# A change to a kernel

A Trainium2 kernel in raw Bass. Each change is traced through the code before it is run; then its result is given, and at the end why.

## The inputs

From the reference program:

~~~python
kernel_name = 'mk_adj_resnorm_d1_adj_r2_861b0e'
_drawn_inputs = setup_inputs
def setup_inputs(seed: int=0):
    np.random.seed(seed)
    _w = jnp.asarray
    def _rec_inputs():
        import jax
        import jax.numpy as jnp
        _gk = jax.random.key(seed)
        x = 7.22e-05 + 1 * jax.random.normal(jax.random.fold_in(_gk, 1), (64, 128, 256), jnp.float32)
        _a = jax.random.bernoulli(jax.random.fold_in(_gk, 2), 0.0625, (64, 128, 128))
        _a = jnp.logical_or(_a, jnp.swapaxes(_a, -1, -2))
        _a = jnp.logical_or(_a, jnp.eye(128, dtype=bool))
        _af = _a.astype(jnp.float32)
        _af = _af * jax.random.uniform(jax.random.fold_in(_gk, 3), (64, 128, 128), jnp.float32, 0.05, 1)
        adj = _af
        return (x, adj)
    x, adj = _rec_inputs()
    def _L0_gnn_setup():
        import jax, jax.numpy as jnp
        import numpy as np
        EPS_LN = 1e-05
        def hypergraph_conv(x, adj, W, b):
            N, C, _ = adj.shape
            H = (adj != 0).astype(x.dtype)
            w = adj.reshape(N, -1)[:, :C]
            xw = jnp.einsum('ncd,hd->nch', x, W)
            Dn = jnp.einsum('nce,ne->nc', H, w)
            Dn = jnp.where(Dn > 0, 1.0 / Dn, 0.0)
            Be = H.sum(axis=1)
            Be = jnp.where(Be > 0, 1.0 / Be, 0.0)
            m = Be[:, :, None] * jnp.einsum('nce,nch->neh', H, xw)
            out = Dn[:, :, None] * jnp.einsum('nce,neh->nch', H, m)
            return out + b
        def layer_norm(x, g, b):
            mu = jnp.mean(x, axis=-1, keepdims=True)
            var = jnp.var(x, axis=-1, keepdims=True)
            return (x - mu) * jax.lax.rsqrt(var + EPS_LN) * g + b
        key = jax.random.key(seed)
        ks = jax.random.split(key, 4)
        N, C, Din, Dh, Dout = (16, 512, 256, 512, 256)
        x = jax.random.normal(ks[0], (N, C, Din), dtype=jnp.float32)
        adj = jax.random.uniform(ks[1], (N, C, C), dtype=jnp.float32, minval=0.1, maxval=1.0)
        W1 = jax.random.normal(ks[2], (Dh, Din), dtype=jnp.float32) * (1.0 / np.sqrt(Din))
        b1 = jnp.zeros((Dh,), dtype=jnp.float32)
        gamma = jnp.ones((Dh,), dtype=jnp.float32)
        beta = jnp.zeros((Dh,), dtype=jnp.float32)
        W2 = jax.random.normal(ks[3], (Dout, Dh), dtype=jnp.float32) * (1.0 / np.sqrt(Dh))
        b2 = jnp.zeros((Dout,), dtype=jnp.float32)
        return {'x': x, 'adj': adj, 'W1': W1, 'b1': b1, 'gamma': gamma, 'beta': beta, 'W2': W2, 'b2': b2}
    _L0_gnn_all = _L0_gnn_setup()
    _L0_gnn_in = {k: v for k, v in _L0_gnn_all.items() if k in ('W1', 'b1', 'gamma', 'beta', 'W2', 'b2')}
    del _L0_gnn_all
    return {'x': x, 'adj': adj, 'L0_gnn_W1': _L0_gnn_in['W1'], 'L0_gnn_b1': _L0_gnn_in['b1'], 'L0_gnn_gamma': _L0_gnn_in['gamma'], 'L0_gnn_beta': _L0_gnn_in['beta'], 'L0_gnn_W2': _L0_gnn_in['W2'], 'L0_gnn_b2': _L0_gnn_in['b2']}
def setup_inputs(seed=0):
    import zlib
    import numpy as np
    out = dict(_drawn_inputs(seed))
    spreads = {'L0_gnn_b1': (0.0, 0.1),
     'L0_gnn_gamma': (1.0, 0.2),
     'L0_gnn_beta': (0.0, 0.1),
     'L0_gnn_b2': (0.0, 0.342)}
    factors = {}
    for name, (base, spread) in spreads.items():
        noise = np.random.default_rng([zlib.crc32(name.encode()), seed]).standard_normal(out[name].shape)
        drawn = base * np.exp(spread * noise) if base else spread * noise
        out[name] = jnp.asarray(drawn.astype(out[name].dtype))
    for name, factor in factors.items():
        out[name] = (out[name] * factor).astype(out[name].dtype)
    return out
~~~

## The kernel

This version passes the check below. Parts that the changes do not touch are left out, as marked.

~~~python
from contextlib import ExitStack
import concourse.bass as bass
from concourse import mybir
ALU = mybir.AluOpType
ACT = mybir.ActivationFunctionType
F32 = mybir.dt.float32
F32R = mybir.dt.float32r
BF16 = mybir.dt.bfloat16
P = 128
# ... lines 10 to 17 stand in the diff
    HID = W1.shape[0]
    DOUT = W2.shape[0]
    KD, KH = DIN // P, HID // P
    G = N // PER
    assert C == P and DIN == DOUT == 2 * P and HID == BANK and G >= 6
    W2COLS = DOUT + 2
# ... lines 24 to 27 left out
    with ExitStack() as ctx:
        def sb(name, shape, dt=F32):
            return ctx.enter_context(nc.sbuf_tensor(name, shape, dt))
        def sem(name):
            return ctx.enter_context(nc.semaphore(name))
        ident = sb("ident", [P, P])
# ... lines 34 to 39 stand in the diff
        w2_raw = sb("w2_raw", [P, KD, HID])
        vec_rows = sb("vec_rows", [KH, P])
        vec = sb("vec", [P, KH])
        w1_hi = sb("w1_hi", [P, KD, HID], F32R)
        w1_lo = sb("w1_lo", [P, KD, HID], F32R)
        gamma_b = sb("gamma_b", [P, HID])
        beta_b = sb("beta_b", [P, HID])
        w2_g = sb("w2_g", [P, KD, HID])
# ... lines 48 to 51 left out
        w2_hi = sb("w2_hi", [P, KH, W2COLS], F32R)
        w2_lo = sb("w2_lo", [P, KH, DOUT], F32R)
# ... lines 54 to 70 left out
        at_sb = sb("at_sb", [P, 3, PER, P])
# ... lines 72 to 74 left out
        r_hi = sb("r_hi", [P, 2, KH, PER * P], F32R)
        r_lo = sb("r_lo", [P, 2, KH, PER * P], F32R)
# ... lines 77 to 83 left out
        g_sb = sb("g_sb", [P, PER, DOUT])
# ... lines 85 to 92 left out
        bank_s = ctx.enter_context(nc.psum_tensor("bank_s", [P, 2, BANK], F32))
        bank_v = ctx.enter_context(nc.psum_tensor("bank_v", [P, 2, BANK], F32))
        bank_g = ctx.enter_context(nc.psum_tensor("bank_g", [P, PER, BANK], F32))
        bank_h, bank_q = bank_s[:, 0], bank_s[:, 1]
        bank_h_bf = bank_h.bitcast(BF16)
        s_parts = bank_s[:, :, 0:2 * HCOLS].rearrange("p b (n e) -> p b n e", n=2)
        last_z = [bank[:, 0:DOUT] for bank in (bank_v[:, 0], bank_v[:, 1], bank_h, bank_q)]
        MEAN = DOUT
        ON_PE = 3
# ... lines 102 to 108 stand in the diff
        first_adj, first_h, first_turned, first_ht = sem("first_adj"), sem("first_h"), sem("first_turned"), sem("first_ht")
        first_b, first_htb, first_s, first_d = sem("first_b"), sem("first_htb"), sem("first_s"), sem("first_d")
# ... lines 111 to 116 stand in the diff
        w2_high_in, gamma_in, beta_in = sem("w2_high_in"), sem("gamma_in"), sem("beta_in")
        w2_scaled, w2_step, w2_mean_ready = sem("w2_scaled"), sem("w2_step"), sem("w2_mean_ready")
        w2_centred, w2_turned, w2_hi_ready, w2_ready = sem("w2_centred"), sem("w2_turned"), sem("w2_hi_ready"), sem("w2_ready")
        beta_scaled, c2_step, c2_mean_ready = sem("beta_scaled"), sem("c2_step"), sem("c2_mean_ready")
        diag_ready, c2_made, c2_ready = sem("diag_ready"), sem("c2_made"), sem("c2_ready")
        h_ready, h_turned, ht_ready = sem("h_ready"), sem("h_turned"), sem("ht_ready")
        h_dma_turned = sem("h_dma_turned")
        d_stored, d_row_in = sem("d_stored"), [sem("d_row_even"), sem("d_row_odd")]
        b_step, b_ready, htb_ready, wcol_ready = sem("b_step"), sem("b_ready"), sem("htb_ready"), sem("wcol_ready")
        s_made, degree_step, d_ready = sem("s_made"), sem("degree_step"), sem("d_ready")
        a_ready, a_turned, at_ready = sem("a_ready"), sem("a_turned"), sem("at_ready")
        u_made, u_hi_ready, u_lo_ready = sem("u_made"), sem("u_hi_ready"), sem("u_lo_ready")
        v_made, relu_ready, sq_ready = sem("v_made"), sem("relu_ready"), sem("sq_ready")
        r_hi_ready, r_lo_ready, pairs_ready = sem("r_hi_ready"), sem("r_lo_ready"), sem("pairs_ready")
        q_ready, q_turned, q_summed = sem("q_ready"), sem("q_turned"), sem("q_summed")
        g_made, stat1_step, var1_ready, rstd1_ready = sem("g_made"), sem("stat1_step"), sem("var1_ready"), sem("rstd1_ready")
        g_ready, y_made, xb_ready, z_ready = sem("g_ready"), sem("y_made"), sem("xb_ready"), sem("z_ready")
        stats_ready, mean2_ready = sem("stats_ready"), sem("mean2_ready")
# ... lines 135 to 140 stand in the diff
            return slice(n * P, (n + 1) * P)
        def graphs(half):
            return slice(0, PER) if half is None else slice(half * (PER // 2), (half + 1) * (PER // 2))
        def each(half):
            return range(PER)[graphs(half)]
# ... lines 146 to 151 stand in the diff
        @block.sync
        def _(sp):
# ... lines 154 to 162 left out
            def turn_h(j):
                sp.wait_ge(h_ready, j + 1)
                if j > ON_PE:
                    sp.wait_ge(h_dma_turned, 16 * (j - ON_PE))
                if j >= ON_PE + 2:
                    sp.wait_ge(ht_ready, j - 1)
                sp.dma_start_transpose(turned_h[:, j % 2], h_sb[:, j % 2].rearrange("p n c -> p (n c)")).then_inc(
                    h_dma_turned, 16)
# ... lines 171 to 224 left out
        def _(pe):
            def turn_h(j):
                pe.wait_ge(h_ready, j + 1)
                if j == 1:
                    pe.wait_ge(at_ready, 1)
                elif j == 2:
                    pe.wait_ge(a_ready, 2)
                for n in range(PER):
                    mm = pe.transpose(bank_h_bf[:, graph(n)], h_sb[:, j % 2, n], ident_b[:, :])
                mm.then_inc(h_turned, 1)
            def make_s(j, half=None):
                if half != 1:
                    pe.wait_ge(htb_ready, j + 1)
                    pe.wait_ge(wcol_ready, j + 1)
                    pe.wait_ge(a_ready, min(j, ON_PE))
                    pe.wait_ge(at_ready, j)
                for n in each(half):
                    mm = pe.matmul(s_parts[:, n // 2, n % 2], ht_sb[:, j % 2, n], htb_sb[:, j % 2, n],
                                   start=True, stop=True)
                if half != 0:
                    mm.then_inc(s_made, 1)
            def turn_a(j):
                pe.wait_ge(a_ready, j + 1)
                for n in range(PER):
                    mm = pe.transpose(turned_a[:, graph(n)], a_sb[:, n], ident[:, :])
                mm.then_inc(a_turned, 1)
# ... lines 251 to 276 left out
            def make_g(i, n):
                if n == PER - 1:
                    pe.wait_ge(q_summed, 2 * i + 2)
                for k in range(KH):
# ... lines 281 to 284 left out
                    pe.matmul(bank_g[:, n, 0:DOUT], r_hi[:, i % 2, k, graph(n)], w2_lo[:, k], start=False, stop=False,
                              skip_group_check=True)
                for k in range(KH):
                    if n == 0:
                        pe.wait_ge(r_lo_ready, i * KH + (k + 1))
                    mm = pe.matmul(bank_g[:, n, 0:W2COLS], r_lo[:, i % 2, k, graph(n)], w2_hi[:, k], start=False,
                                   stop=(k == KH - 1))
                if n % 2:
                    mm.then_inc(g_made, 1)
# ... lines 294 to 309 stand in the diff
                pe.wait_ge(g_ready, i * 2)
                for n in range(PER):
                    mm = pe.transpose(turned_q[:, graph(n)], q_sb[:, graph(n)], ident[:, :])
                mm.then_inc(q_turned, 1)
            def make_y(i, half):
                pe.wait_ge(g_ready, i * 2 + (half + 1))
                if i < LAST - 2:
                    pe.wait_ge(relu_ready, (i + 1) * KH + 3 + half)
                elif i == LAST - 2:
                    pe.wait_ge(at_ready, G)
                else:
                    pe.wait_ge(z_ready, 2 * (i - 1) + half + 1)
                for n in each(half):
# ... lines 323 to 337 stand in the diff
                    mm = pe.transpose(bank_v[:, c, graph(k)], w1_raw[:, k, graph(c)], ident[:, :])
                mm.then_inc(w1_turned, 1)
            def turn_w2(c):
# ... lines 341 to 347 stand in the diff
                for n in each(half):
                    mm = pe.transpose(bank_g[:, 2 + half].bitcast(BF16)[:, graph(n)], h_sb[:, 0, n], ident_b[:, :])
                mm.then_inc(h_turned if half else first_turned, 1)
            def make_first_s(half):
                pe.wait_ge(htb_ready if half else first_htb, 1)
                pe.wait_ge(wcol_ready, 1)
                for n in each(half):
                    mm = pe.matmul(s_parts[:, half, n % 2], ht_sb[:, 0, n], htb_sb[:, 0, n], start=True, stop=True)
                mm.then_inc(s_made if half else first_s, 1)
            def turn_first_a(half):
                pe.wait_ge(a_ready if half else first_a, 1)
                for n in each(half):
                    mm = pe.transpose(bank_s[:, half, graph(n % 2)], a_sb[:, n], ident[:, :])
# ... lines 361 to 375 left out
            def make_first_v():
                def add(k, c, w, u, first=False, last=False):
                    return pe.matmul(bank_v[:, k], w[:, c, graph(k)], u[:, c], start=first, stop=last,
                                     skip_group_check=True)
# ... lines 380 to 388 left out
                for k in range(2):
                    add(k, 1, w1_hi, u_hi)
                    add(k, 1, w1_lo, u_hi)
                    pe.wait_ge(u_lo_ready, KD)
                    add(k, 1, w1_hi, u_lo, last=True).then_inc(v_made, 1)
            def make_c2():
                pe.wait_ge(diag_ready, KD)
                pe.wait_ge(at_ready, 2)
# ... lines 397 to 411 stand in the diff
            turn_first_a(0)
            turn_w1(1)
            pe.wait_ge(weights_in[0], 16)
            pe.transpose(bank_g[:, 1, 0:KH], vec_rows[:, :], ident[0:KH, 0:KH]).then_inc(vec_turned, 1)
            turn_first_a(1)
            make_first_u()
# ... lines 418 to 425 stand in the diff
            for i in range(G):
                if i == LAST:
                    add_last_xb(0)
                if i:
# ... lines 430 to 451 stand in the diff
                    make_y(i, 0)
                make_g(i, 3)
# ... lines 454 to 460 stand in the diff
                    turn_a(2)
                if i and i + 3 < G:
                    make_s(i + 3, 0)
                if i < LAST - 1:
                    make_y(i, 0)
                make_y(i, 1)
                if i + 3 < G:
# ... lines 468 to 485 stand in the diff
            def read_ht(j):
                if j < ON_PE:
                    act.wait_ge(h_turned, j + 1)
                else:
                    act.wait_ge(h_dma_turned, 16 * (j - ON_PE + 1))
                act.wait_ge(b_ready, j)
                if j >= 2:
                    act.wait_ge(s_made, j - 1)
                for n in range(PER):
                    source = bank_h_bf[:, graph(n)] if j < ON_PE else turned_h[:, j % 2, n]
                    ins = nc.scalar.activation(ht_sb[:, j % 2, n], source, ACT.Copy,
                                               accum_out=members[:, n:n + 1])
                ins.then_inc(ht_ready, 1)
            def make_htb(j):
                act.wait_ge(b_ready, j + 1)
                if j >= 2:
                    act.wait_ge(s_made, j - 1)
                for n in range(PER):
                    ins = nc.scalar.activation(htb_sb[:, j % 2, n, 0:P], ht_sb[:, j % 2, n], ACT.Copy,
                                               scale=binv[:, 1, n:n + 1])
                ins.then_inc(htb_ready, 1)
# ... lines 507 to 517 left out
            def split_u(j):
                for c in range(KD):
                    act.wait_ge(u_made, j * KD + (c + 1))
                    nc.scalar.activation(u_hi[:, c], (bank_v if j else bank_g)[:, c], ACT.Copy).then_inc(u_hi_ready, 1)
            def read_first_ht(half):
                act.wait_ge(h_turned if half else first_turned, 1)
                for n in each(half):
                    ins = nc.scalar.activation(ht_sb[:, 0, n], bank_g[:, 2 + half].bitcast(BF16)[:, graph(n)], ACT.Copy,
                                               accum_out=members[:, n:n + 1])
                ins.then_inc(ht_ready if half else first_ht, 1)
# ... lines 528 to 533 stand in the diff
                                     ACT.Copy).then_inc(at_ready if half else first_at, 1)
            def relu(i, k):
                act.wait_ge(v_made, i * KH + (k + 1))
                if i:
                    act.wait_ge(r_lo_ready, (i - 1) * KH + (k + 1))
                nc.scalar.activation(r_sb[:, k], bank_v[:, k % 2], ACT.Relu,
                                     bias=vec[:, k:k + 1]).then_inc(relu_ready, 1)
            def square(i, k):
                act.wait_ge(relu_ready, i * KH + (k + 1))
                if i:
# ... lines 544 to 550 stand in the diff
                if half:
# ... lines 552 to 557 stand in the diff
                    act.wait_ge(var1_ready, i * 2)
                for n in range(PER):
                    ins = nc.scalar.activation(scratch[:, n], turned_q[:, graph(n)], ACT.Copy, scale=1.0 / HID,
                                               accum_out=sum_sq[:, n:n + 1])
                    if n % 2:
                        ins.then_inc(q_summed, 1)
            def normalise_last():
                act.wait_ge(stored[1], landed(LAST - 2, 2))
                for part, graphs_done in enumerate((each(0), [2])):
                    act.wait_ge(last_shift2_ready, part + 1)
                    for n in graphs_done:
                        ins = nc.scalar.activation(z_sb[:, 1, n], last_z[n], ACT.Identity,
                                                   bias=last_shift2[:, n:n + 1], scale=rstd2[:, 1, n:n + 1])
                    ins.then_inc(last_out_ready[part], 1)
                act.wait_ge(last_out_ready[1], 1)
                act.dma_start(out_dram[:, LAST * PER + 2:LAST * PER + 3], z_sb[:, 1, 2:3]).then_inc(stored[1], 16)
            act.dma_start(edge_rows[:, :], adj[:, 0, :]).then_inc(edges_in, 16)
            act.dma_start(vec_rows[:, :], b1.rearrange("(k p) -> k p", p=P)).then_inc(weights_in[0], 16)
# ... lines 576 to 590 stand in the diff
            split_w1(1)
            split_u(0)
            read_ht(1)
            act.wait_ge(vec_ready, 1)
            relu(0, 0)
# ... lines 596 to 638 stand in the diff
                if i == 0:
                    read_at(2)
                square(i + 1, 3)
                if i:
                    normalise(i - 1, 1)
                if i + 2 < G:
                    split_u(i + 2)
        @block.vector
        def _(dve):
            def make_h(j):
                dve.wait_ge(adj_in[j % 3], landed(j, 3))
                if 2 <= j < ON_PE + 2:
                    dve.wait_ge(h_turned, j - 1)
                elif j >= ON_PE + 2:
                    dve.wait_ge(h_dma_turned, 16 * (j - 2 - ON_PE + 1))
                nc.vector.tensor_scalar(h_sb[:, j % 2], adj_sb[:, j % 3], 0.0, None,
                                        ALU.not_equal).then_inc(h_ready, 1)
# ... lines 656 to 668 left out
            def make_b(j):
                dve.wait_ge(ht_ready, j + 1)
                nc.vector.tensor_scalar(binv[:, 0], members[:, :], 1.0, None, ALU.max).then_inc(b_step, 1)
                dve.wait_ge(b_step, j + 1)
                dve.wait_ge(htb_ready, j)
                nc.vector.reciprocal(binv[:, 1], binv[:, 0]).then_inc(b_ready, 1)
# ... lines 675 to 702 left out
            def split_r(i, k):
                dve.wait_ge(r_hi_ready, i * KH + (k + 1))
                if i >= 2:
                    dve.wait_ge(g_made, (i - 1) * 2)
                nc.vector.tensor_tensor(r_lo[:, i % 2, k], r_sb[:, k], r_hi[:, i % 2, k].bitcast(F32),
                                        ALU.subtract).then_inc(r_lo_ready, 1)
# ... lines 709 to 717 left out
            def add_squares(i):
                for pair in range(2):
                    add_pair(i, pair)
                add_pairs(i)
            def make_z(i, half):
# ... lines 723 to 728 left out
                nc.vector.scalar_tensor_tensor(out=z_sb[:, i % 2, pair].rearrange("p n d -> p (n d)"),
                                               in0=xb_sb[:, i % 2, pair].rearrange("p n d -> p (n d)"),
                                               scalar=2.0, in1=y_bank(i, half), op0=ALU.mult,
                                               op1=ALU.add).then_inc(z_ready, 1)
            def take_stats2(i, half):
                dve.wait_ge(z_ready, i * 2 + (half + 1))
                for n in each(half):
# ... lines 736 to 744 stand in the diff
                    ins = nc.vector.bn_aggr(mv_sb[:, last, n], bn_sb[:, n])
                ins.then_inc(mean2_ready, 1)
                dve.wait_ge(mean2_ready, done + 1)
                nc.vector.tensor_scalar(mean2[:, last, part], mv_sb[:, last, part, 0], -1.0, None, ALU.mult)
                nc.vector.tensor_scalar(var2[:, last, part], mv_sb[:, last, part, 1], EPS, None,
                                        ALU.add).then_inc(var2_ready, 1)
            def centre_w2(c):
                dve.wait_ge(w2_scaled, c + 1)
                nc.vector.bn_stats(w2_bn[:, 0, c], w2_g[:, c]).then_inc(w2_step, 1)
                dve.wait_ge(w2_step, c + 1)
                nc.vector.bn_aggr(w2_mv[:, 0, c], w2_bn[:, 0, c]).then_inc(w2_mean_ready, 1)
# ... lines 756 to 765 stand in the diff
                dve.wait_ge(c2_step, c + 1)
                nc.vector.bn_aggr(w2_mv[:, 1, c], w2_bn[:, 1, c]).then_inc(c2_mean_ready, 1)
                dve.wait_ge(c2_mean_ready, c + 1)
                nc.vector.tensor_scalar(c2_diag[:, c], ident[:, :], w2_mv[:, 1, c, 0:1], float(HID), ALU.mult,
                                        ALU.mult).then_inc(diag_ready, 1)
            def read_c2():
                dve.wait_ge(c2_made, 1)
                nc.vector.tensor_copy(c2[:, :], bank_q[:, 0:DOUT]).then_inc(c2_ready, 1)
# ... lines 774 to 777 left out
            def make_first_htb(half):
                part = graphs(half)
# ... lines 780 to 798 left out
            def split_w1(c):
                dve.wait_ge(w1_hi_ready, c + 1)
                nc.vector.tensor_tensor(w1_lo[:, c], bank_v[:, c], w1_hi[:, c].bitcast(F32),
                                        ALU.subtract).then_inc(w1_ready, 1)
            def make_at(j, half):
# ... lines 804 to 807 left out
                ins = nc.vector.tensor_tensor(at_sb[:, j % 3, graphs(half)], s_parts[:, half, :, 0:P],
                                              d_row[:, j % 2].rearrange("p (c n) -> p n c", n=PER)[:, graphs(half)],
# ... lines 810 to 815 stand in the diff
            make_first_htb(1)
# ... lines 817 to 819 left out
            for n in each(1):
                ins = nc.vector.tensor_scalar(a_sb[:, n], s_parts[:, 1, n % 2, 0:P], dinv[:, 0, n:n + 1], None, ALU.mult)
            ins.then_inc(a_ready, 1)
            split_w1(0)
# ... lines 824 to 853 stand in the diff
                    take_stats2(i - 1, 0)
                    take_stats2(i - 1, 1)
# ... lines 856 to 862 stand in the diff
                if i == LAST - 1:
                    make_z(i, 0)
                    take_stats2(i, 0)
# ... lines 866 to 874 stand in the diff
                    make_z(i, 0)
# ... lines 876 to 878 left out
                    split_r(i + 1, 2)
                    split_r(i + 1, 3)
                else:
                    split_r(i + 1, 2)
# ... lines 883 to 888 left out
            def make_last_var1(n):
                dve.wait_ge(last_g_made if n == 2 else g_made, 1 if n == 2 else G * 2)
                dve.wait_ge(q_summed, G * 2)
                nc.vector.scalar_tensor_tensor(out=stat1[:, 0, n:n + 1], in0=bank_g[:, n, MEAN:MEAN + 1],
                                               scalar=bank_g[:, n, MEAN + 1:MEAN + 2], in1=sum_sq[:, n:n + 1],
                                               op0=ALU.mult, op1=ALU.add).then_inc(last_step, 1)
                dve.wait_ge(last_step, n - 1)
                nc.vector.tensor_scalar(stat1[:, 1, n:n + 1], stat1[:, 0, n:n + 1], 0.0, EPS, ALU.max,
                                        ALU.add).then_inc(last_var1, 1)
            def read_last_g(n):
                dve.wait_ge(last_rstd1, n - 1)
                nc.vector.scalar_tensor_tensor(out=g_sb[:, n], in0=bank_g[:, n, 0:DOUT], scalar=rstd1[:, n:n + 1],
                                               in1=c2[:, :], op0=ALU.mult, op1=ALU.add).then_inc(last_g_ready, 1)
# ... lines 902 to 908 stand in the diff
                    ins = nc.vector.bn_stats(bn_sb[:, n], last_z[n])
# ... lines 910 to 916 stand in the diff
            read_last_g(2)
            read_last_g(3)
            for half in range(2):
# ... lines 920 to 926 stand in the diff
        def _(pool):
            def copy_w(j):
                pool.wait_ge(edges_ready, 1)
                if j >= 2:
                    pool.wait_ge(s_made, j - 1)
                nc.gpsimd.tensor_copy(htb_sb[:, j % 2, :, P],
                                      edge_cols[:, j * PER:(j + 1) * PER]).then_inc(wcol_ready, 1)
            def inverse_std1(i, half):
                part = graphs(half)
# ... lines 936 to 938 left out
            def add_b2(i, half=None):
# ... lines 940 to 952 left out
                nc.gpsimd.tensor_tensor(xb_sb[:, i % 2, part], x_sb[:, i % 3, part],
                                        b2_half[:, :].unsqueeze(1).to_broadcast([P, n, DOUT]),
                                        ALU.add).then_inc(xb_ready, 2 if half is None else 1)
            def split_r(i, k):
                pool.wait_ge(relu_ready, i * KH + (k + 1))
                if i >= 2:
                    pool.wait_ge(g_made, (i - 1) * 2)
# ... lines 960 to 972 stand in the diff
                nc.gpsimd.tensor_tensor(shift2[:, part], mean2[:, 0, part], rstd2[:, 0, part],
                                        ALU.mult).then_inc(shift2_ready, 1)
            nc.gpsimd.memset(ident_b[:, :], 0.0).then_inc(consts_zeroed, 1)
            nc.gpsimd.memset(ident[:, :], 0.0).then_inc(consts_zeroed, 1)
            for n, m in enumerate((ident_b, ident)):
# ... lines 978 to 981 left out
            for n, mean in enumerate((1.0 / HID, -1.0 / HID)):
                nc.gpsimd.memset(w2_hi[:, :, DOUT + n:DOUT + n + 1].bitcast(F32), mean)
            nc.gpsimd.memset(ones[:, :], 1.0).then_inc(consts_ready, 1)
            copy_w(0)
            copy_w(1)
            pool.wait_ge(gamma_in, 16)
            for c in range(KD):
                pool.wait_ge(w2_high_in if c else weights_in[2], 16)
# ... lines 990 to 997 stand in the diff
            nc.gpsimd.tensor_scalar(b2_half[:, :], b2_half[:, :], 0.5, 1.0, ALU.mult,
# ... lines 999 to 1027 stand in the diff
def kernel(**inputs):
    import numpy as _np
# ... lines 1030 to 1042 left out
~~~

## The check

Each version is built for the chip and then run in the instruction-level simulator with its race detector on. The run must end, and the outputs must be finite and agree with the reference within bounds. A version can fail by a data race, a semaphore race, a deadlock, NaN or inf, wrong values, a read of memory that it has not written, or a refusal by the build. The simulator fills memory that was never written with NaN and refuses most reads of bytes that still belong to an earlier tile. The race detector takes semaphore waits and drains, with what follows from them, as order. Queue order serves between TensorE's matmuls and transposes, except in the row-tile case below; on another engine it does not order a compute instruction's write after an earlier compute instruction's read, whatever the distance. It also counts as data races, when nothing orders them, two engines on one PSUM bank and 32-partition quadrant, reads included; two matmuls from different row tiles of one tiling mode into one bank and quadrant; and two Pool instructions in which different Q7 cores both read or both write the same 16 partitions, the cores being counted from each operand's start partition. A wait on an engine's compute instruction covers its earlier compute instructions. Most reads of SBUF or PSUM bytes last written under another tensor's name are refused, padding included.

## Change 1, to the kernel above

~~~diff
--- before.py
+++ after.py
@@ -10,8 +10,8 @@
 PER = 4
 BANK = 512
 EPS = 1e-5
-WARM_UP = 13
-KEEP_WARM = 13
+WARM_UP = 22
+KEEP_WARM = 2
 TINY = 1.1754944e-38
 def hypergraph_block(nc, x, adj, W1, b1, gamma, beta, W2, b2, out):
     N, C, DIN = x.shape
@@ -34,6 +34,7 @@
         ident_b = sb("ident_b", [P, P], BF16)
         ones = sb("ones", [P, P])
         ident_2 = sb("ident_2", [P, P])
+        warm_b = sb("warm_b", [P, P], BF16)
         half_power = sb("half_power", [P, PER])
         warm = sb("warm", [P, 1])
         w1_raw = sb("w1_raw", [P, KH, DIN])
@@ -102,7 +103,7 @@
         turned_a = bank_q
         d_rows = nc.dram_tensor("d_rows", [G, P, PER], F32, kind="Internal").ap()
         turned_q = bank_g[:, PER - 1]
-        w2_turned_in = bank_g[:, 2:4].rearrange("p b (k o) -> p (b k) o", k=2)
+        w2_turned_in = bank_g[:, 2:4].rearrange("p c (k o) -> p c k o", k=KH)
         weights_in = [sem(f"weights_in{n}") for n in range(4)]
         edges_in, edges_turned, edges_ready = sem("edges_in"), sem("edges_turned"), sem("edges_ready")
         adj_in = [sem(f"adj_in{n}") for n in range(3)]
@@ -111,6 +112,7 @@
         first_a, first_a_turned, first_at = sem("first_a"), sem("first_a_turned"), sem("first_at")
         x_in = [sem(f"x_in{n}") for n in range(3)]
         stored = [sem("stored_even"), sem("stored_odd")]
+        warm_ready = sem("warm_ready")
         consts_zeroed, consts_ready = sem("consts_zeroed"), sem("consts_ready")
         vec_turned, vec_ready = sem("vec_turned"), sem("vec_ready")
         w1_turned, w1_hi_ready, w1_ready = sem("w1_turned"), sem("w1_hi_ready"), sem("w1_ready")
@@ -135,6 +137,7 @@
         var2_ready, rstd2_ready, shift2_ready = sem("var2_ready"), sem("rstd2_ready"), sem("shift2_ready")
         out_ready, last_out_ready = sem("out_ready"), [sem("last_out_low"), sem("last_out_2"), sem("last_out_3")]
         last_shift2_ready = sem("last_shift2_ready")
+        older_low_done = sem("older_low_done")
         half_out_ready, last_g_made, last_step = sem("half_out_ready"), sem("last_g_made"), sem("last_step")
         last_var1, last_rstd1, last_g_ready, last_y_made = (sem(f"last_{n}") for n in ("var1", "rstd1", "g_ready", "y_made"))
         def graph(n):
@@ -146,6 +149,8 @@
         def landed(j, ring):
             return 16 * (j // ring + 1)
         LAST = G - 1
+        def norm_step(i, half):
+            return i + 1 if half is None else LAST + 2 * (i - LAST + 1) + half
         def y_bank(i, half):
             return (bank_s if i >= LAST - 2 else bank_v)[:, half]
         block = ctx.enter_context(nc.Block())
@@ -294,16 +299,26 @@
                 elif i == LAST and n == 2:
                     mm.then_inc(last_g_made, 1)
             def make_first_g():
-                pe.wait_ge(w2_hi_ready, 1)
-                for part, ready, last in ((r_hi, r_hi_ready, False), (r_lo, r_lo_ready, True)):
+                def add(n, k, r, w, cols, first=False, last=False):
+                    return pe.matmul(bank_g[:, n, 0:cols], r[:, 0, k, graph(n)], w[:, k], start=first, stop=last,
+                                     skip_group_check=True)
+                pe.wait_ge(w2_hi_ready, KD)
+                for n in range(2):
                     for k in range(KH):
-                        pe.wait_ge(ready, k + 1)
-                        pe.matmul(bank_g[:, 0, 0:W2COLS], part[:, 0, k, graph(0)], w2_hi[:, k],
-                                  start=(k == 0 and not last), stop=(last and k == KH - 1), skip_group_check=True)
-                pe.wait_ge(w2_ready, 1)
-                for k in range(KH):
-                    pe.matmul(bank_g[:, 0, 0:DOUT], r_hi[:, 0, k, graph(0)], w2_lo[:, k], start=False, stop=(k == KH - 1),
-                              skip_group_check=True)
+                        pe.wait_ge(r_hi_ready, k + 1)
+                        add(n, k, r_hi, w2_hi, W2COLS, first=(k == 0))
+                for k in range(KH - 1):
+                    pe.wait_ge(r_lo_ready, k + 1)
+                    for n in range(2):
+                        add(n, k, r_lo, w2_hi, W2COLS)
+                pe.wait_ge(w2_ready, KD)
+                for n in range(2):
+                    for k in range(KH):
+                        add(n, k, r_hi, w2_lo, DOUT)
+                pe.wait_ge(r_lo_ready, KH)
+                for n in range(2):
+                    mm = add(n, KH - 1, r_lo, w2_hi, W2COLS, last=True)
+                mm.then_inc(g_made, 1)
             def turn_q(i):
                 pe.wait_ge(q_ready, i + 1)
                 pe.wait_ge(q_summed, i * 2)
@@ -323,15 +338,18 @@
                     mm = pe.matmul(y_bank(i, half)[:, (n % 2) * DOUT:(n % 2 + 1) * DOUT], at_sb[:, i % 3, n], g_sb[:, n],
                                    start=True, stop=True)
                 mm.then_inc(y_made, 1)
-            def add_last_xb(half):
+            def add_last_xb(half, only=None):
                 pe.wait_ge(consts_ready, 5)
                 pe.wait_ge(xb_ready, LAST * 2 + half + 1)
-                for n in each(half):
+                for n in each(half) if only is None else [only]:
                     if half:
                         pe.wait_ge(z_ready, LAST * 2 - 3 + n)
                     else:
                         pe.wait_ge(relu_ready, G * KH - 1 + n)
                     pe.matmul(last_z[n], ident_2[:, :], xb_sb[:, 1, n], start=True, stop=False)
+            def keep_warm(times):
+                for _ in range(times):
+                    pe.matmul(bank_q[:, graph(0)], warm_b[:, :], warm_b[:, :], start=True, stop=True)
             def turn_w1(c):
                 pe.wait_ge(weights_in[1], 16)
                 for k in range(KH):
@@ -341,7 +359,7 @@
                 pe.wait_ge(w2_centred, c + 1)
                 pe.wait_ge(ht_ready, 1)
                 for k in range(KH):
-                    mm = pe.transpose(w2_turned_in[:, k, graph(c)], w2_g[:, c, graph(k)], ident[:, :])
+                    mm = pe.transpose(w2_turned_in[:, c, k], w2_g[:, c, graph(k)], ident[:, :])
                 mm.then_inc(w2_turned, 1)
             def turn_first_h(half):
                 pe.wait_ge(h_ready if half else first_h, 1)
@@ -397,15 +415,15 @@
                 for c in range(KD):
                     mm = pe.matmul(bank_q[:, graph(c)], ones[:, :], c2_diag[:, c], start=True, stop=True)
                 mm.then_inc(c2_made, 1)
+            pe.wait_ge(warm_ready, 1)
+            keep_warm(WARM_UP)
             pe.wait_ge(consts_ready, 2)
-            for _ in range(WARM_UP):
-                pe.transpose(bank_q[:, :].bitcast(BF16)[:, graph(0)], ident_b[:, :], ident_b[:, :])
             turn_first_h(0)
+            keep_warm(KEEP_WARM)
+            turn_first_h(1)
             pe.wait_ge(edges_in, 16)
             pe.transpose(bank_g[:, 0, 0:N], edge_rows[:, :], ident[0:N, 0:N]).then_inc(edges_turned, 1)
-            turn_first_h(1)
-            for _ in range(KEEP_WARM):
-                pe.transpose(bank_q[:, :].bitcast(BF16)[:, graph(0)], ident_b[:, :], ident_b[:, :])
+            keep_warm(5 * KEEP_WARM)
             make_first_s(0)
             make_first_s(1)
             turn_w1(0)
@@ -418,8 +436,8 @@
             turn_h(1)
             make_first_v()
             make_v(0, 2)
+            turn_w2(0)
             make_v(0, 3)
-            turn_w2(0)
             turn_w2(1)
             make_s(1)
             make_first_g()
@@ -430,22 +448,19 @@
                     make_g(i, 0)
                 if 0 < i < LAST:
                     turn_q(i)
-                make_g(i, 1)
-                if i == 0:
-                    turn_a(1)
-                    turn_h(2)
+                if i:
+                    make_g(i, 1)
                 if i == LAST:
                     turn_q(i)
                 elif i:
                     make_v(i + 1, 0)
                 make_g(i, 2)
                 if i == 0:
+                    turn_a(1)
+                    turn_h(2)
+                    turn_q(0)
                     make_u(1)
-                    turn_q(0)
-                    make_c2()
                     make_v(1, 0)
-                    pe.wait_ge(c2_ready, 1)
-                    make_s(2)
                 elif i < LAST:
                     make_v(i + 1, 1)
                 if i == LAST - 1:
@@ -454,7 +469,10 @@
                 if i == LAST:
                     break
                 if i == 0:
+                    make_c2()
                     make_v(1, 1)
+                    pe.wait_ge(c2_ready, 1)
+                    make_s(2)
                 make_v(i + 1, 2)
                 make_v(i + 1, 3)
                 if i == 0:
@@ -468,18 +486,17 @@
                     make_s(i + 3, 1 if i else None)
                 if i + 2 < G:
                     make_u(i + 2)
-            for half in range(2):
-                if half:
-                    add_last_xb(1)
-                for n in each(half):
-                    if half:
-                        pe.wait_ge(last_g_ready, n - 1)
-                    else:
-                        pe.wait_ge(g_ready, LAST * 2 + 1)
-                    mm = pe.matmul(last_z[n], at_sb[:, LAST % 3, n], g_sb[:, n], start=False, stop=True)
-                    if half:
-                        mm.then_inc(last_y_made, 1)
-                if half == 0:
+            for n in range(PER):
+                if n % 2 == 0:
+                    add_last_xb(1, 2 + n // 2)
+                if n >= 2:
+                    pe.wait_ge(last_g_ready, n - 1)
+                else:
+                    pe.wait_ge(g_ready, LAST * 2 + 1)
+                mm = pe.matmul(last_z[n], at_sb[:, LAST % 3, n], g_sb[:, n], start=False, stop=True)
+                if n >= 2:
+                    mm.then_inc(last_y_made, 1)
+                elif n == 1:
                     mm.then_inc(y_made, 1)
         @block.scalar
         def _(act):
@@ -528,6 +545,10 @@
             def split_w1(c):
                 act.wait_ge(w1_turned, c + 1)
                 nc.scalar.activation(w1_hi[:, c], bank_v[:, c], ACT.Copy).then_inc(w1_hi_ready, 1)
+            def split_w2(c):
+                act.wait_ge(w2_turned, c + 1)
+                nc.scalar.activation(w2_hi[:, :, graph(c)], w2_turned_in[:, c],
+                                     ACT.Copy).then_inc(w2_hi_ready, 1)
             def read_first_at(half):
                 act.wait_ge(a_turned if half else first_a_turned, 1)
                 nc.scalar.activation(at_sb[:, 0, graphs(half)].rearrange("p n c -> p (n c)"), bank_s[:, half, 0:2 * P],
@@ -544,7 +565,7 @@
                     act.wait_ge(pairs_ready, i * 2)
                 nc.scalar.activation(sq_sb[:, k], r_sb[:, k], ACT.Square).then_inc(sq_ready, 1)
             def normalise(i, half):
-                act.wait_ge(shift2_ready, i + 1)
+                act.wait_ge(shift2_ready, i + 1 if i < LAST - 1 else norm_step(i, half))
                 for n in each(half):
                     ins = nc.scalar.activation(z_sb[:, i % 2, n], z_sb[:, i % 2, n], ACT.Identity,
                                                bias=shift2[:, n:n + 1], scale=rstd2[:, 0, n:n + 1])
@@ -552,6 +573,8 @@
                     ins.then_inc(out_ready, 1)
                 elif i == LAST - 1:
                     ins.then_inc(half_out_ready, 1)
+                elif i == LAST - 2:
+                    ins.then_inc(older_low_done, 1)
             def sum_q(i):
                 act.wait_ge(q_turned, i + 1)
                 if i:
@@ -576,15 +599,15 @@
             act.wait_ge(consts_ready, 2)
             nc.scalar.activation(warm[:, :], ident[:, 0:1], ACT.Copy)
             read_first_ht(0)
+            read_first_ht(1)
             act.wait_ge(edges_turned, 1)
             nc.scalar.activation(edge_cols[:, :], bank_g[:, 0, 0:N], ACT.Copy).then_inc(edges_ready, 1)
-            read_first_ht(1)
             act.wait_ge(first_d, 3)
             for n in each(0):
                 ins = nc.scalar.activation(a_sb[:, n], s_parts[:, 0, n, 0:P], ACT.Copy, scale=dinv[:, 0, n:n + 1])
             ins.then_inc(first_a, 1)
+            read_first_at(0)
             split_w1(0)
-            read_first_at(0)
             act.wait_ge(vec_turned, 1)
             nc.scalar.activation(vec[:, :], bank_g[:, 1, 0:KH], ACT.Copy).then_inc(vec_ready, 1)
             read_first_at(1)
@@ -596,43 +619,42 @@
             relu(0, 1)
             make_htb(1)
             relu(0, 2)
+            split_w2(0)
             relu(0, 3)
-            act.wait_ge(w2_turned, KD)
-            nc.scalar.activation(w2_hi[:, :, 0:DOUT], w2_turned_in, ACT.Copy).then_inc(w2_hi_ready, 1)
+            split_w2(1)
             square(0, 0)
             square(0, 1)
+            square(0, 2)
+            square(0, 3)
             make_a(1)
-            square(0, 2)
             read_at(1)
-            square(0, 3)
             read_ht(2)
             for i in range(G):
                 if i == 0:
                     split_u(1)
-                    make_htb(2)
-                    read_ht(3)
                 if i and i + 3 < G:
                     read_ht(i + 3)
+                if i == LAST:
+                    normalise(i - 1, 0)
                 sum_q(i)
                 if i == LAST:
-                    normalise(i - 1, 0)
                     normalise(i - 1, 1)
                     normalise_last()
                     break
                 if i == 0:
-                    relu(1, 0)
-                    square(1, 0)
+                    make_htb(2)
+                    read_ht(3)
+                elif i + 3 < G:
+                    make_htb(i + 3)
+                relu(i + 1, 0)
+                square(i + 1, 0)
+                relu(i + 1, 1)
+                square(i + 1, 1)
+                if i:
+                    normalise(i - 1, 0)
+                else:
                     make_htb(3)
                     make_a(2)
-                else:
-                    if i + 3 < G:
-                        make_htb(i + 3)
-                    relu(i + 1, 0)
-                    square(i + 1, 0)
-                relu(i + 1, 1)
-                square(i + 1, 1)
-                if i:
-                    normalise(i - 1, 0)
                 relu(i + 1, 2)
                 square(i + 1, 2)
                 relu(i + 1, 3)
@@ -736,9 +758,11 @@
                     ins = nc.vector.bn_stats(bn_sb[:, n], z_sb[:, i % 2, n])
                 ins.then_inc(stats_ready, 1)
             def make_var2(i, half=None):
-                part, done = graphs(half), i + (half or 0)
-                last = 0 if half is None else 1
-                if half is None and i:
+                part, done = graphs(half), norm_step(i, half) - 1
+                last = 1 if i == LAST else 0
+                if half == 0 and i == LAST - 1:
+                    dve.wait_ge(older_low_done, 1)
+                elif i and i < LAST:
                     dve.wait_ge(out_ready, i)
                 dve.wait_ge(stats_ready, i * 2 + (2 if half is None else half + 1))
                 for n in each(half):
@@ -756,10 +780,10 @@
                 dve.wait_ge(w2_mean_ready, c + 1)
                 nc.vector.tensor_scalar(w2_g[:, c], w2_g[:, c], w2_mv[:, 0, c, 0:1], None,
                                         ALU.subtract).then_inc(w2_centred, 1)
-            def split_w2():
-                dve.wait_ge(w2_hi_ready, 1)
-                nc.vector.tensor_tensor(w2_lo[:, :, :], w2_turned_in, w2_hi[:, :, 0:DOUT].bitcast(F32),
-                                        ALU.subtract).then_inc(w2_ready, 1)
+            def split_w2(c):
+                dve.wait_ge(w2_hi_ready, c + 1)
+                nc.vector.tensor_tensor(w2_lo[:, :, graph(c)], w2_turned_in[:, c],
+                                        w2_hi[:, :, graph(c)].bitcast(F32), ALU.subtract).then_inc(w2_ready, 1)
             def sum_beta(c):
                 dve.wait_ge(beta_scaled, c + 1)
                 nc.vector.bn_stats(w2_bn[:, 1, c], w2_beta[:, c]).then_inc(c2_step, 1)
@@ -810,6 +834,7 @@
                                               ALU.mult)
                 if half:
                     ins.then_inc(at_ready, 1)
+            nc.vector.memset(warm_b[:, :], 1.0).then_inc(warm_ready, 1)
             make_first_h(0)
             make_first_h(1)
             make_first_htb(0)
@@ -824,30 +849,27 @@
             make_h(1)
             split_w1(1)
             split_u(0)
+            make_b(1)
             centre_w2(0)
-            make_b(1)
             centre_w2(1)
             split_r(0, 0)
             split_r(0, 1)
+            split_w2(0)
+            split_r(0, 2)
+            split_w2(1)
+            make_d(1)
+            split_r(0, 3)
             make_h(2)
-            split_r(0, 2)
-            split_r(0, 3)
-            split_w2()
-            make_d(1)
+            add_squares(0)
+            make_h(3)
+            make_b(2)
             sum_beta(0)
-            sum_beta(1)
-            make_h(3)
             for i in range(LAST):
-                if i == 0:
-                    add_squares(0)
-                    make_b(2)
                 if i and i + 2 < G:
                     make_d(i + 2)
                 split_u(i + 1)
                 if i == 0:
-                    read_c2()
-                    make_b(3)
-                    make_d(2)
+                    sum_beta(1)
                 if i:
                     if i + 3 < G:
                         make_b(i + 3)
@@ -856,7 +878,11 @@
                 make_var1(i, 0)
                 if i:
                     make_var2(i - 1)
+                else:
+                    read_c2()
                 read_g(i, 0)
+                if i == 0:
+                    make_b(3)
                 if i + 4 < G:
                     make_h(i + 4)
                 split_r(i + 1, 0)
@@ -866,9 +892,13 @@
                 if i and i + 2 < G:
                     make_at(i + 2, 0)
                 make_var1(i, 1)
+                if i == LAST - 1:
+                    make_var2(i, 0)
                 if i and i + 2 < G:
                     make_at(i + 2, 1)
                 read_g(i, 1)
+                if i == 0:
+                    make_d(2)
                 split_r(i + 1, 1)
                 add_pair(i + 1, 0)
                 if i + 2 < LAST:
@@ -902,7 +932,7 @@
             def take_last_stats2(half):
                 if half == 0:
                     dve.wait_ge(y_made, LAST * 2 + 1)
-                    dve.wait_ge(mean2_ready, LAST)
+                    dve.wait_ge(mean2_ready, norm_step(LAST - 1, 1))
                 for n in each(half):
                     if half:
                         dve.wait_ge(last_y_made, n - 1)
@@ -910,7 +940,7 @@
                 ins.then_inc(stats_ready, 1)
             take_stats2(LAST - 1, 1)
             make_var1(LAST, 0)
-            make_var2(LAST - 1)
+            make_var2(LAST - 1, 1)
             make_last_var1(2)
             read_g(LAST, 0)
             make_last_var1(3)
@@ -920,7 +950,7 @@
                 take_last_stats2(half)
                 make_var2(LAST, half)
             dve.wait_ge(stored[1], landed(LAST - 2, 2))
-            dve.wait_ge(rstd2_ready, G + 1)
+            dve.wait_ge(rstd2_ready, norm_step(LAST, 1))
             nc.vector.tensor_scalar(z_sb[:, 1, 3], last_z[3], mean2[:, 1, 3:4], rstd2[:, 1, 3:4], ALU.add,
                                     ALU.mult).then_inc(last_out_ready[2], 1)
         @block.gpsimd
@@ -960,13 +990,13 @@
                 nc.gpsimd.tensor_scalar(r_hi[:, i % 2, k], r_sb[:, k], 1.0, 1.0, ALU.mult,
                                         ALU.mult).then_inc(r_hi_ready, 1)
             def inverse_std2(i, half=None):
-                part, done = graphs(half), i + (half or 0)
-                last = 0 if half is None else 1
+                part, done = graphs(half), norm_step(i, half) - 1
+                last = 1 if i == LAST else 0
                 pool.wait_ge(var2_ready, done + 1)
                 nc.gpsimd.tensor_tensor(rstd2[:, last, part], var2[:, last, part], half_power[:, part],
                                         ALU.pow).then_inc(rstd2_ready, 1)
                 pool.wait_ge(rstd2_ready, done + 1)
-                if half is not None:
+                if i == LAST:
                     nc.gpsimd.tensor_tensor(last_shift2[:, part], mean2[:, 1, part], rstd2[:, 1, part],
                                             ALU.mult).then_inc(last_shift2_ready, 1)
                     return
@@ -990,8 +1020,9 @@
                 nc.gpsimd.tensor_tensor(w2_g[:, c], w2_raw[:, c], gamma_b[:, :], ALU.mult).then_inc(w2_scaled, 1)
             for k in range(KH):
                 split_r(0, k)
+            copy_w(2)
             pool.wait_ge(beta_in, 16)
-            pool.wait_ge(r_lo_ready, KH)
+            pool.wait_ge(q_ready, 1)
             for c in range(KD):
                 nc.gpsimd.tensor_tensor(w2_beta[:, c], w2_raw[:, c], beta_b[:, :], ALU.mult).then_inc(beta_scaled, 1)
             pool.wait_ge(weights_in[3], 16)
@@ -999,29 +1030,33 @@
                                     ALU.mult).then_inc(consts_ready, 1)
             nc.gpsimd.tensor_scalar(ident_2[:, :], ident[:, :], 2.0, 1.0, ALU.mult, ALU.mult).then_inc(consts_ready, 1)
             pool.wait_ge(consts_ready, 5)
-            copy_w(2)
             for i in range(LAST):
                 if i + 3 < G:
                     copy_w(i + 3)
-                for half in range(2):
-                    add_b2(i, half)
+                add_b2(i, 0)
+                if i:
+                    add_b2(i, 1)
                 inverse_std1(i, 0)
                 if i == LAST - 1:
                     add_b2(LAST, 0)
                 split_r(i + 1, 0)
                 if i:
                     inverse_std2(i - 1)
+                else:
+                    add_b2(0, 1)
                 split_r(i + 1, 1)
                 inverse_std1(i, 1)
+                if i == LAST - 1:
+                    inverse_std2(i, 0)
                 split_r(i + 1, 2)
                 split_r(i + 1, 3)
             add_b2(LAST, 1)
             inverse_std1(LAST, 0)
-            inverse_std2(LAST - 1)
             for n in each(1):
                 pool.wait_ge(last_var1, n - 1)
                 nc.gpsimd.tensor_tensor(rstd1[:, n:n + 1], stat1[:, 1, n:n + 1], half_power[:, n:n + 1],
                                         ALU.pow).then_inc(last_rstd1, 1)
+            inverse_std2(LAST - 1, 1)
             for half in range(2):
                 inverse_std2(LAST, half)
 _INS = ["x", "adj", "L0_gnn_W1", "L0_gnn_b1", "L0_gnn_gamma", "L0_gnn_beta", "L0_gnn_W2", "L0_gnn_b2"]
~~~

### Trace

1. Hunks in order.
- Constants: WARM_UP 22, KEEP_WARM 2.
- New buffer `warm_b`; new semaphores `warm_ready` and `older_low_done`.
- `w2_turned_in` becomes [p, c, k, o], one bank (2 + c) per c.
- `norm_step` is the new count for mean2, var2, rstd2 and shift2.
- `make_first_g` covers banks 0 and 1 of `bank_g` and increments `g_made`.
- `add_last_xb(half, only)` and `keep_warm` on `bank_q`; edge transpose moved after `turn_first_h(1)`.
- PE order at i = 0: `turn_w2(0)` earlier; `turn_a(1)`, `turn_h(2)`, `turn_q(0)`, `make_u(1)`, `make_c2`, `make_s(2)` moved. The PE tail interleaves n.
- ACT: `split_w2(c)`, `read_first_at(0)` ahead of `split_w1(0)`, squares, `make_htb(2)`, `read_ht(3)` and `normalise(LAST-1,0)` moved.
- DVE: memset of `warm_b`, `split_w2(c)`, `make_var2` by halves for LAST-1; `make_b`, `make_d`, `sum_beta`, `read_c2` moved.
- Pool: `copy_w(2)`, a wait on `q_ready` in place of `r_lo_ready`, `add_b2(0,1)` moved, `inverse_std2` by halves.

2. Warm-up. Is `warm_b` written before it is read? `nc.vector.memset(warm_b[:, :], 1.0).then_inc(warm_ready, 1)` writes all 128 columns, and PE does `pe.wait_ge(warm_ready, 1)`. The operands are bf16 with an fp32 PSUM output of 128 columns. The 22, 2 and 10 matmuls write `bank_q` before `make_first_s(1)`, and nothing shown reads that bank until `make_first_s` has refilled it in PE order. `warm_b` adds 256 bytes per partition. Closed.

3. Edges. `edge_rows` is turned into `bank_g[:, 0]` after `turn_first_h(1)`, and ACT reads it after `read_first_ht(1)`. Both queues changed alike, and `copy_w(0)` waits `edges_ready`. `turn_first_h(1)` needs only DVE's second h. No cycle.

4. W2 split. 512/4 = 128, so `w2_turned_in[:, c]` is [P,4,128], equal to `w2_hi[:, :, graph(c)]`. `turn_w2(1)` writes bank 3 while ACT or DVE may read bank 2, so they are in different banks. ACT waits `w2_turned` c+1; DVE waits `w2_hi_ready` c+1. Banks 2 and 3 held the first h; `ht_ready` 1 closes that read. The later `make_g(0,2)` and `turn_q(0)` follow PE's `w2_ready` KD, which covers both readers.

5. `make_first_g`. Each bank gets `first=(k == 0)` once, in its own bank; the Trainium skill says the clear covers one bank, so alternating n does no harm. Terms: r_hi·w2_hi for k 0..3, r_lo·w2_hi for 0..2 and then 3, r_hi·w2_lo for 0..3, complete for n = 0 and 1. The two mean columns of `w2_hi` were set by Pool memsets before its `r_hi_ready`, so that wait covers them. `g_made` is 1 here and 2 after `make_g(0,3)`, the old counts. Banks 0 and 1 held U; `u_lo_ready` KD in `make_first_v` orders DVE's reads.

6. Start-up cycles.
- ACT runs relu(0,2), split_w2(0), relu(0,3), split_w2(1).
- PE runs make_v(0,2), turn_w2(0), make_v(0,3), turn_w2(1), in matching order.
- DVE runs split_r(0,0), split_r(0,1), split_w2(0), split_r(0,2), split_w2(1), make_d(1), split_r(0,3).
- make_d(1) needs make_s(1), which PE issues before `make_first_g`, whose last wait is `r_lo_ready` 4. No cycle.
- Pool's `q_ready` 1 needs `add_squares(0)`, which needs ACT's four squares, all before anything that needs beta. `sum_beta(0)` follows.
- DVE's make_b(2) wants `ht_ready` 3. PE gets to turn_h(2) after make_g(0,2) and turn_a(1), which needs a_ready 2 from make_a(1). Met.

7. Iteration 0. PE order: make_g(0,2), turn_a(1), turn_h(2), turn_q(0), make_u(1), make_v(1,0), make_g(0,3), make_c2, make_v(1,1), wait c2_ready, make_s(2).
- ACT: split_u(1), sum_q(0), make_htb(2), read_ht(3). sum_q(0) frees make_g(0,3).
- DVE: split_u(1), sum_beta(1), make_var1(0,0), read_c2. `diag_ready` KD precedes make_c2. make_s(2) then frees make_d(2), which now follows read_g(0,1); make_var1(0,1) needs g_made 2.
- Pool supplies the second rstd1 after relu(1,1), which needs make_v(1,1), issued before the c2 wait.
- `bank_q`: turned A is read (`at_ready` 2) before make_c2; c2 is read (`c2_ready`) before make_s(2). Closed.

8. Does `read_g(0,0)` read `c2` safely? `read_c2()` now stands just before it on DVE, after make_var1(0,0). A route through var1_ready and Pool's rstd1 no longer covers the c2 write, because make_var1 was issued earlier. The Trainium skill says a same-engine read after write on VectorE needs a semaphore. `tensor_copy(c2[:, :], ...).then_inc(c2_ready, 1)` offers one, but the body of `read_g` is left out, so whether it waits `c2_ready` cannot be seen. Open.

9. WAR on r_sb: relu(1,0) needs v_made 5, which needs u_lo of graph block 1 from DVE, issued after add_squares(0), which waited sq_ready. Ordered. `copy_w(2)` waits s_made 1, so slot 0's column is free.

10. Normalisation counts. Steps 0..LAST-2 give 1..LAST-1; LAST-1 gives LAST and LAST+1; LAST gives LAST+2 and LAST+3. `make_var2(LAST-1,0)` waits `older_low_done`, raised by normalise(LAST-2,0), the reader of the low shift2 and rstd2; Pool overwrites after var2_ready. The high half waits `out_ready` LAST-1, raised by normalise(LAST-2,1). Each bn_aggr read of bn_sb is ordered by mean2_ready, for the tail by `norm_step(LAST - 1, 1)`.
In the last loop trip, normalise(LAST-2,0) needs relu(LAST,1) and Pool's inverse_std2(LAST-2), both before what make_var2(LAST-1,0) holds up. Closed.

11. Tail. PE n = 0 adds xb for 2, n = 2 adds xb for 3. z_ready thresholds 2·LAST-1 and 2·LAST match the readers of bank_h and bank_q. ACT's normalise(LAST-1,0) wants shift2 LAST, made by Pool inside the loop; normalise(LAST-1,1) follows sum_q(LAST), so Pool's wait on last_var1, which needs that sum_q, is met. The final DVE wait is LAST+3, the last rstd2.

12. Every visible chain closes. The riskiest new access is `read_g(0,0)` on c2, which an unseen wait on `c2_ready` would close. The printed code waits explicitly for same-engine values elsewhere (`c2_step`, `c2_mean_ready`, `last_step`), so such a wait is plausible but not shown. The other candidate, reuse of low shift2, closes at `dve.wait_ge(older_low_done, 1)`. Forecast: a pass, with a data race on c2 as the alternative.

Verdict before the run: it passes the check (chance of passing: 69 in 100).

### Result

The version passed the check. It also gave the right result on a Trainium2 chip.

## Why change 1 passed

A near version failed with a data race:

~~~text
PsumBankConflict: PSUM bank conflict (core 0): Activation READ(bank_g) and the earlier PE WRITE(bank_g) both use PSUM bank 6, partitions 0-31, and nothing orders them: the earlier instruction is PE instruction #98 and engine Activation is only synchronized with PE instructions through #90.
Prior Instruction I-414 :  PE Matmult out=[dt.float32@bank_g_set+1408:[[2048, 128], [1, 128]]] in=[dt.float32@ident_set:[[128, 128], [1, 128]], dt.float32@w2_g_set+640:[[1024, 128], [1, 128]]] start_tensor_calc=True stop_tensor_calc=True is_transpose=True tile_size=(128, 128) tile_position=(0, 0) 
[cut]
~~~

From that version to this one:

~~~diff
--- before.py
+++ after.py
@@ -104,5 +104,5 @@
         d_rows = nc.dram_tensor("d_rows", [G, P, PER], F32, kind="Internal").ap()
         turned_q = bank_g[:, PER - 1]
-        w2_turned_in = bank_g[:, 2:4].rearrange("p b (k o) -> p (b k) o", k=2)
+        w2_turned_in = bank_g[:, 2:4].rearrange("p c (k o) -> p c k o", k=KH)
         weights_in = [sem(f"weights_in{n}") for n in range(4)]
         edges_in, edges_turned, edges_ready = sem("edges_in"), sem("edges_turned"), sem("edges_ready")
@@ -360,5 +360,5 @@
                 pe.wait_ge(ht_ready, 1)
                 for k in range(KH):
-                    mm = pe.transpose(w2_turned_in[:, k, graph(c)], w2_g[:, c, graph(k)], ident[:, :])
+                    mm = pe.transpose(w2_turned_in[:, c, k], w2_g[:, c, graph(k)], ident[:, :])
                 mm.then_inc(w2_turned, 1)
             def turn_first_h(half):
@@ -548,5 +548,5 @@
             def split_w2(c):
                 act.wait_ge(w2_turned, c + 1)
-                nc.scalar.activation(w2_hi[:, :, graph(c)], w2_turned_in[:, :, graph(c)],
+                nc.scalar.activation(w2_hi[:, :, graph(c)], w2_turned_in[:, c],
                                      ACT.Copy).then_inc(w2_hi_ready, 1)
             def read_first_at(half):
@@ -783,5 +783,5 @@
             def split_w2(c):
                 dve.wait_ge(w2_hi_ready, c + 1)
-                nc.vector.tensor_tensor(w2_lo[:, :, graph(c)], w2_turned_in[:, :, graph(c)],
+                nc.vector.tensor_tensor(w2_lo[:, :, graph(c)], w2_turned_in[:, c],
                                         w2_hi[:, :, graph(c)].bitcast(F32), ALU.subtract).then_inc(w2_ready, 1)
             def sum_beta(c):
~~~

The easiest place to break is the W2 turn, now handled in two parts. ACT runs `split_w2(0)` after only `act.wait_ge(w2_turned, c + 1)`, so PE's `turn_w2(1)` may still be writing. What keeps them apart is `rearrange("p c (k o) -> p c k o", k=KH)`: c = 0 fills bank 2 of `bank_g` and c = 1 fills bank 3. DVE's `split_w2(0)` and ACT's `split_w2(1)` are separated the same way.

The near version kept `"p b (k o) -> p (b k) o"` with k=2, so each c owned half the columns of both banks. Its message shows this: `bank_g_set+1408` is 2·512 + 384, bank 2 of `bank_g`, column 256 + 128, so k = 1 and c = 1. `w2_g_set+640` is 512 + 128, again c = 1, k = 1. `bank_g` starts after four banks, hence PSUM bank 6. The Activation read is likely `split_w2(0)`; its instruction is cut.

The deciding rule, one engine per bank and 32-partition quadrant unless ordered, comes from the message, and the Trainium skill's PSUM page agrees. In the kernel before the change, `act.wait_ge(w2_turned, KD)` protected the old layout.

The trace in hindsight. Step 4 decided it: `turn_w2(1)` in bank 3 against readers of bank 2, the risk that the near version met, although step 12 ranked another access as riskiest. 

Steps 6, 7, 9 and 10 rest partly on left-out bodies (`add_pair`, `make_var1`, `make_v`). Step 8 left open whether `read_g(0,0)` is ordered after the write of `c2`. The pass settles that the race detector found an order there, likely a wait in the left-out part of `read_g`, but not which line gives it. The chip's right result does not by itself show that order. The near version on a chip: not run.

To carry over. When one wait over a PSUM region is split into per-part waits so that engines overlap, work out each part's bank from the rearrange: the parts need separate banks (or quadrants), because disjoint columns of one bank still collide.
